# A change to a kernel

A Trainium2 kernel in raw Bass. Each change is traced through the code before it is run; then its result is given, and at the end why.

## The inputs

From the reference program:

~~~python
kernel_name = 'mk_flamingo_gated_d2_seqx_r8_79eb75'
~~~

The reference program's inputs, by name, type and shape:

~~~text
x: float32 [16, 128, 256]
ctx_2048: float32 [16, 128, 256]
g_xattn: float32 [2]
g_ffn: float32 [2]
L0_xattn_ssm_kernel: float32 [16, 256]
L0_xattn_D: float32 [16]
L0_ffn_w12: float32 [8, 256, 256]
L0_ffn_w3: float32 [8, 256, 128]
L0_ffn_router_w: float32 [8, 256]
L0_ffn_expert_bias: float32 [8]
L0_ffn_sw1: float32 [1024, 256]
L0_ffn_sw2: float32 [1024, 256]
L0_ffn_sw3: float32 [256, 1024]
L1_ffn_Wr: float32 [32, 256]
L1_ffn_br: float32 [32]
L1_ffn_W1: float32 [32, 128, 256]
L1_ffn_W2: float32 [32, 256, 128]
L1_ffn_Ws1: float32 [256, 256]
L1_ffn_Ws2: float32 [256, 256]
~~~

## The kernel

This version passes the check below. Parts that the changes do not touch are left out, as marked.

~~~python
from contextlib import ExitStack
import concourse.bass as bass
from concourse import mybir
F32 = mybir.dt.float32
F32R = mybir.dt.float32r
BF16 = mybir.dt.bfloat16
ALU = mybir.AluOpType
ACT = mybir.ActivationFunctionType
AX_X = mybir.AxisListType.X
P = 128
NB = 16
D = 256
T = NB * P
NH0, HD0 = 16, 8
NH1, HD1 = 16, 16
# ... lines 16 to 19 left out
SCALE1 = HD1 ** -0.5
ROUTE_SCALE = 2.5
BLK = 512
# ... lines 23 to 27 left out
S = 4
# ... lines 29 to 32 left out
        ins.then_inc(self.sem, by)
        self.n += by
        return self.n
def ap_of(view, offset, dims):
    return bass.AP(view.tensor, view.offset + offset, [list(view.ap[0])] + dims)
def build(nc, x, ctx_win, k_blk, v_rows, g_x, g_f, kpad, d_skip, wu0, rw0, eb0, wu1, rw1, br1,
          ident_c, anti_c, identb_c, causal_c, out):
    top = ExitStack()
    with top:
        def sb(name, shape, dt=F32, ctx=top):
# ... lines 43 to 51 stand in the diff
        rstd = sb("rstd", [P, NB])
        ident = sb("ident", [P, P])
        tg = sb("tg", [P, 4])
        router = {tag: (sb(f"router_{tag}", [P, 2, E]), sb(f"router_bias_{tag}", [P, E])) for tag, E in (("f0", E0), ("f1", E1))}
        mhalf = sb("mhalf", [P, NB])
        vpe = sb("vpe", [P, NB])
        nmean = sb("neg_mean", [P, NB])
        nshift = sb("neg_mean_scaled", [P, NB])
        gates0 = nc.dram_tensor("gates0", (E0, T), F32, kind="Internal").ap()
        gates1 = nc.dram_tensor("gates1", (E1, T), F32, kind="Internal").ap()
# ... lines 62 to 72 left out
        def keep_clock(pe, bank_, n):
            for _ in range(n):
                pe.matmul(bank_[:, 0:P], ident[:], ident[:], start=True, stop=True)
        deviation_sems = {p: (sem(f"{p}_moments"), sem(f"{p}_var_ready"), sem(f"{p}_rstd_ready")) for p in ("a", "f0", "c", "f1")}
        shift_sems = {p: (sem(f"{p}_mean_negated"), sem(f"{p}_shift_ready")) for p in ("a", "c")}
        shift_sems["f0"] = shift_sems["f1"] = shift_sems["a"]
        SHIFT0 = {"a": 0, "c": 0, "f0": 2, "f1": 3}
        def part_of(phase, part):
            first = BPB if phase == "a" else 2 * BPB
            return slice(first, NB) if part else slice(0, first)
        def variances(dve, phase, part):
            moments_made, ready, _ = deviation_sems[phase]
            bs = part_of(phase, part)
# ... lines 86 to 88 left out
            dve.wait_ge(moments_made, part + 1)
            dve.tensor_scalar(vpe[:, bs], mv[:, bs, 1], EPS, None, ALU.add).then_inc(ready, 1)
        def deviations(pool, phase, part):
            _, ready, done = deviation_sems[phase]
            bs = part_of(phase, part)
            pool.wait_ge(ready, part + 1)
            pool.tensor_tensor(rstd[:, bs], vpe[:, bs], mhalf[:, bs], ALU.pow).then_inc(done, 1)
        def negated(dve, phase, part):
            bs = part_of(phase, part)
            dve.tensor_scalar(nmean[:, bs], mv[:, bs, 0], -1.0, None, ALU.mult).then_inc(shift_sems[phase][0], 1)
        def shifts(pool, phase, part):
            bs = part_of(phase, part)
            pool.wait_ge(shift_sems[phase][0], SHIFT0[phase] + part + 1)
            pool.wait_ge(deviation_sems[phase][2], part + 1)
# ... lines 103 to 112 left out
        def feed_forward(tag, E, U, gated, wu, gates, tgcol, route, final):
# ... lines 114 to 118 left out
            KP_ = 2 * U
            NK = 2 * KP_
# ... lines 121 to 139 left out
            s_lgc = sem(f"{tag}_logits_copied")
# ... lines 141 to 155 left out
            s_yd = sem(f"{tag}_y_done")
# ... lines 157 to 166 left out
            prep = bk(3)
            def out_turned(pe, p, s, i, dst):
# ... lines 169 to 171 left out
                for j in (2 * i, 2 * i + 1):
                    for c in range(2):
                        last = pe.transpose(dst[:, (j % 2) * D + c * P:(j % 2) * D + (c + 1) * P],
                                            mem.out_scaled[:, s, c, j * P:(j + 1) * P], ident[:])
                last.then_inc(s_ot, 1)
            def out_added(dve, p, s, i, src):
# ... lines 178 to 181 left out
                dve.tensor_tensor(xv, src, xv, ALU.add).then_inc(s_xa, 1)
# ... lines 183 to 186 left out
            def acc(s):
                return bank[2 + s]
            def where(K):
                Nu, s = K // 2, K % 2
                if final and K >= NK - 4:
                    Nu, s = NK // 2 - 2 + K % 2, (K - NK + 4) // 2
# ... lines 193 to 200 left out
            def spread_bank(j):
                return bk((2, 0, 1, 3)[j])
# ... lines 203 to 225 left out
            def w_hi(act, Nu):
# ... lines 227 to 229 left out
                act.activation(mem.whi[:, Nu % S, 0:WC], mem.wraw[:, Nu % S, 0:WC], ACT.Copy).then_inc(s_wh, 1)
            def w_lo(eng, Nu):
                eng.wait_ge(s_wh, Nu + 1)
                eng.tensor_tensor(mem.wlo[:, Nu % S, 0:WC], mem.wraw[:, Nu % S, 0:WC], mem.whi[:, Nu % S, 0:WC].bitcast(F32),
                                  ALU.subtract).then_inc(s_wo, 1)
            def y_lo(eng, K):
                eng.wait_ge(s_yh, K + 1)
                eng.tensor_tensor(mem.ylo[:, K % S, :], mem.y[:, K % S, :], mem.yhi[:, K % S, :].bitcast(F32),
                                  ALU.subtract).then_inc(s_yl, 1)
            def router_hi(act):
                act.wait_ge(s_rl, 64)
                act.activation(rwh[:].rearrange("p c e -> p (c e)"), rwf[:].rearrange("p c e -> p (c e)"), ACT.Copy).then_inc(s_rw, 1)
            def router_lo(dve):
                dve.wait_ge(s_rw, 1)
                dve.tensor_tensor(rwl[:], rwf[:], rwh[:].bitcast(F32), ALU.subtract).then_inc(s_rw, 1)
            def rows_of(m):
                return (mem.xn_early if gated and m < 2 else mem.xn)[:, m % 2]
            def normed_row(act, m, j):
                b = m * BPB + j
                act.wait_ge(shift_sems[tag][1], SHIFT0[tag] + 1)
                last = act.activation(rows_of(m)[:, j, :], X[:, b, :], ACT.Identity, bias=nshift[:, b:b + 1], scale=rstd[:, b:b + 1])
                if j == BPB - 1:
                    last.then_inc(s_n, 1)
            def transposed(pe, m, c, dst):
                pe.wait_ge(s_n, m + 1)
                for j in range(BPB):
                    last = pe.transpose(dst[:, j * P:(j + 1) * P], rows_of(m)[:, j, c * P:(c + 1) * P], ident[:])
                last.then_inc(s_t, 1)
            def x_hi(act, m, c, src):
                act.wait_ge(s_t, 2 * m + c + 1)
                act.activation(mem.xh[m // 2][:, c, m % 2 * BLK:(m % 2 + 1) * BLK], src, ACT.Copy).then_inc(s_h, 1)
            def x_lo(dve, m, c, src):
                dve.wait_ge(s_h, 2 * m + c + 1)
                tok = slice(m % 2 * BLK, (m % 2 + 1) * BLK)
                dve.tensor_tensor(mem.xl[m // 2][:, c, tok], src, mem.xh[m // 2][:, c, tok].bitcast(F32), ALU.subtract).then_inc(s_l, 1)
            def logits_t(pe, m, dst):
                pe.wait_ge(s_l, 2 * m + 2)
                tok = slice(m % 2 * BLK, (m % 2 + 1) * BLK)
# ... lines 268 to 273 left out
            def logits_t_copy(act, m, src):
# ... lines 275 to 277 left out
                act.activation(lts, src[0:E, :], ACT.Copy).then_inc(s_lc, 1)
            def logits(pe, m, dst):
                pe.wait_ge(s_lc, m + 1)
                for j in range(BPB):
                    last = pe.transpose(dst[:, j * E:(j + 1) * E], lts[:, j * P:(j + 1) * P], ident[0:E, 0:E])
                last.then_inc(s_lg, 1)
            def logits_copy(dve, m, src):
# ... lines 285 to 287 left out
                rt.logits(dve, src[:, 0:BPB * E].rearrange("p (b e) -> p b e", e=E),
                          slice((m % 2) * BPB, (m % 2 + 1) * BPB), s_lgc)
            def sync(sp):
                def gate_rows(K):
# ... lines 292 to 297 left out
                    if j >= S + SPREAD:
                        sp.wait_ge(s_gu if gated else s_yd, j - S + 1)
# ... lines 300 to 304 left out
                for K in range(NK):
# ... lines 306 to 312 left out
                    if not final and K == NK - 16:
                        attention_loads(sp)
                if final:
                    rows = out.rearrange("(b p) d -> p b d", p=P)
                    for i in range(8):
                        sp.wait_ge(s_xa, i + 1)
                        sp.dma_start(rows[:, 2 * i:2 * i + 2, :], X[:, 2 * i:2 * i + 2, :]).then_inc(s_fin, 16)
# ... lines 320 to 331 left out
            def scalar(act):
                def hidden(K):
                    act.wait_ge(s_hg, K + 1)
                    if gated:
                        if K >= S:
                            act.wait_ge(s_yd, K - S + 1)
                        act.activation(mem.r[:, K % S, :], bk(2 * K % 3), ACT.Silu).then_inc(s_ac, 1)
                    else:
                        act.activation(mem.r[:, K % S, :], bk(K % 3), ACT.Relu).then_inc(s_ac, 1)
# ... lines 341 to 345 left out
                def y_hi(K):
                    if gated:
                        act.wait_ge(s_yd, K + 1)
                    elif shared(K):
                        act.wait_ge(s_sq, K + 1)
                    else:
                        act.wait_ge(s_yd, nth_routed(K) + 1)
                    if K >= S:
                        act.wait_ge(s_od, K - S + 1)
                    act.activation(mem.yhi[:, K % S, :], mem.y[:, K % S, :], ACT.Copy).then_inc(s_yh, 1)
                def out_scaled(p, s):
                    act.wait_ge(s_od, NK - 2 + 2 * s if final and p > 0 else p * KP_ + KP_ - 1 + s)
                    if p > 0:
                        act.wait_ge(s_ot, 2 * s + 2)
                    for c in range(1 if final and p > 0 and s > 0 else 2):
                        last = act.activation(mem.out_scaled[:, s, c, :], acc(s)[:, c, :], ACT.Copy, scale=tg[:, tgcol:tgcol + 1])
                    last.then_inc(s_os, 1)
                def sigmoid(p):
                    act.wait_ge(s_lgc, 2 * p + 2)
# ... lines 365 to 367 left out
                def gates_t_copy(m):
# ... lines 369 to 371 left out
                    act.activation(gts[:, m % 2, :], prep[0:E, :], ACT.Copy).then_inc(s_gc, 1)
# ... lines 373 to 375 left out
                for K in range(NK):
# ... lines 377 to 410 left out
                    if not final:
                        attention_ahead_act(act, NK - K)
                for K in range(NK - LY, NK):
# ... lines 414 to 418 left out
            def vector(dve):
                def gated_y(K):
# ... lines 421 to 430 left out
                    dve.tensor_tensor(mem.y[:, K % S, :], bk((2 * K + 1) % 3), (mem.r if shared(K) else mem.y)[:, K % S, :],
                                      ALU.mult).then_inc(s_yd, 1)
                def squared_y(K):
# ... lines 434 to 443 left out
                    dve.tensor_tensor(mem.y[:, K % S, :], mem.y[:, K % S, :], gate, ALU.mult).then_inc(s_yd, 1)
                def residual(p, s, i, src):
                    out_added(dve, p, s, i, src)
                def normed(m):
# ... lines 448 to 450 left out
                    for j in range(BPB):
                        b = m * BPB + j
                        last = dve.tensor_scalar(rows_of(m)[:, j, :], X[:, b, :], mv[:, b, 0:1], rstd[:, b:b + 1],
                                                 ALU.subtract, ALU.mult)
# ... lines 455 to 474 left out
                for K in range(NK):
# ... lines 476 to 525 left out
                for K in range(NK - LY, NK):
                    y_lo(dve, K)
                if final:
                    for i in range(2):
                        residual(1, 0, i, bk(i))
                    dve.wait_ge(s_od, NK)
                    dve.wait_ge(s_ot, 4)
                    dve.tensor_scalar(mem.out_scaled[:, 1, 1, :], acc(1)[:, 1, :], tg[:, tgcol:tgcol + 1], None, ALU.mult).then_inc(s_oh, 1)
                    for i in range(2):
                        residual(1, 1, i, bk(2 + i))
            def tensor(pe):
                def h_half(K, a):
                    Nu, p, n, s = where(K)
                    o = bk((2 * K + a) % 3) if gated else bk(K % 3)
                    xs = slice(s * BLK, (s + 1) * BLK)
                    m = 0
                    for c in range(2):
                        wc = slice(a * D + c * P, a * D + (c + 1) * P)
                        for w_, x_ in ((mem.whi, mem.xh), (mem.whi, mem.xl), (mem.wlo, mem.xh)):
                            last = pe.matmul(o, w_[:, Nu % S, wc], x_[p][:, c, xs], start=(m == 0), stop=(m == 5))
                            m += 1
                    return last
                def h_prod(K):
                    pe.wait_ge(s_wo, where(K)[0] + 1)
                    if gated:
                        if K >= 2:
                            pe.wait_ge(s_yd, K - 1)
# ... lines 553 to 558 left out
                    else:
                        if K >= 3:
                            pe.wait_ge(s_ac, K - 2)
                        if 0 <= K - 2 * NS - 4 < 3:
                            pe.wait_ge(s_yd, K - 2 * NS - 3)
                        h_half(K, 0).then_inc(s_hg, 1)
                def o_prod(K):
# ... lines 566 to 575 left out
                    for c in range(2):
                        wc = slice(WC - D + c * P, WC - D + (c + 1) * P)
                        for m, (w_, y_) in enumerate(((mem.whi, mem.yhi), (mem.whi, mem.ylo), (mem.wlo, mem.yhi))):
                            last = pe.matmul(acc(s)[:, c, :], w_[:, Nu % S, wc], y_[:, K % S, :],
                                             start=(n == 0 and m == 0), stop=(n == U - 1 and m == 2), skip_group_check=True)
                    last.then_inc(s_od, 1)
                def gates_t(m):
# ... lines 583 to 585 left out
                    for j in range(BPB):
                        last = pe.transpose(prep[0:E, j * P:(j + 1) * P], gt[:, (m % 2) * BPB + j, :], ident[:])
                    last.then_inc(s_gT, 1)
                def gate_spread(K):
# ... lines 590 to 595 left out
                    for j in range(BPB):
                        row = gt[:, s * BPB + j, n - NS:n - NS + 1].broadcast_to((P, P))
                        last = pe.transpose(spread_bank(nth_routed(K))[:, j * P:(j + 1) * P], row, ident[:])
# ... lines 599 to 606 left out
                    tail.out_rows(pe, NB - 1)
                for K in range(1 if gated else 2, LA):
                    h_prod(K)
                for K in range(NK):
                    if K + LA < NK:
                        h_prod(K + LA)
                    if GATES_T[0] == K and not gated:
                        gates_t(0)
                    if gated and K == 0:
                        for j in range(2, 4):
# ... lines 617 to 624 stand in the diff
                        pe.wait_ge(s_xa, 4)
                        for i in range(2):
                            out_turned(pe, 1, 0, i, bk(i))
                    if K in prep_at:
                        m, stage = prep_at[K]
                        if stage == "t0":
                            if m == 2:
                                pe.wait_ge(s_gc, 2)
                                if SPREAD:
                                    pe.wait_ge(s_yd, SPREAD)
                            else:
                                pe.wait_ge(s_lgc, 3)
# ... lines 637 to 657 left out
                    if not final:
                        attention_ahead_pe(pe, NK - K)
                if final:
                    for i in range(2):
                        out_turned(pe, 1, 1, i, bk(2 + i))
# ... lines 663 to 667 left out
            F.s_l, F.s_lc, F.s_lgc, F.s_rw, F.s_wo, F.s_os = s_l, s_lc, s_lgc, s_rw, s_wo, s_os
# ... lines 669 to 679 left out
        class Route0:
# ... lines 681 to 692 left out
            def logits(self, dve, src, bs, ready):
                dve.tensor_copy(self.lg[:, bs, :], src).then_inc(ready, 1)
            def gates(self, dve):
                def step(ins):
                    dve.wait_ge(self.st.sem, self.st.up(ins))
                step(dve.tensor_tensor(self.pd[:, :, 0:E0], self.sc[:], self.bias[:].unsqueeze(1).broadcast_to((P, 2 * BPB, E0)), ALU.add))
# ... lines 699 to 701 left out
                step(dve.tensor_reduce(self.sm[:], self.wt[:], AX_X, ALU.add))
                step(dve.tensor_scalar(self.sm[:], self.sm[:], 1e-9, None, ALU.add))
                step(dve.reciprocal(self.rc[:], self.sm[:]))
            def scaled(self, dve, ready):
                dve.tensor_tensor(self.gt[:], self.wt[:], self.rc[:].unsqueeze(2).broadcast_to((P, 2 * BPB, E0)),
                                  ALU.mult).then_inc(ready, 1)
        class Route1:
# ... lines 709 to 726 left out
            def logits(self, dve, src, bs, ready):
                dve.tensor_tensor(self.lg[:, bs, :], src, self.bias[:].unsqueeze(1).broadcast_to((P, BPB, E1)), ALU.add).then_inc(ready, 1)
            def gates(self, dve):
# ... lines 730 to 756 left out
                step(dve.tensor_reduce(self.sm[:], self.wt[:], AX_X, ALU.add))
                step(dve.tensor_scalar(self.sm[:], self.sm[:], 1e-20, None, ALU.add))
                step(dve.reciprocal(self.rc[:], self.sm[:]))
                step(dve.tensor_tensor(self.wt[:], self.wt[:], self.rc[:].unsqueeze(2).broadcast_to((P, 2 * BPB, E1)), ALU.mult))
            def scaled(self, dve, ready):
                dve.tensor_scalar(self.gt[:], self.wt[:], ROUTE_SCALE, None, ALU.mult).then_inc(ready, 1)
        def context_stage():
            A = Stage()
            pa = ExitStack()
            NG, NQ = NB // BPB, NB
            WIN, COLS, KR = 16, 52, 4
            CW = sb("ctx_windows", [P, NG, 4, 2, 16, WIN], ctx=pa)
            KV = sb("pair_products", [P, KR, 2, 16, COLS], ctx=pa)
# ... lines 770 to 794 left out
            x_bank = bk(7)
            REDUCE_AT = {2: 0, 3: 1, 4: 2, 5: 3}
            TURN_AT = {5: 0, 6: 1}
            def acc_bank(b):
                return bk(7 if b >= NB - BPB and b % 2 else 6)[:, 0:D]
            def a_sync(sp):
                xv = x.rearrange("(b p) d -> p b d", p=P)
                def rows(i):
                    sp.dma_start(X[:, 4 * i:4 * i + 4, :], xv[:, 4 * i:4 * i + 4, :]).then_inc(s_x[i], 16)
                def kernel_table(hq):
                    src = bass.AP(kpad.tensor, kpad.offset + 4 * hq * 384, [[1, P], [384, 4], [1, D]])
                    sp.dma_start(TM[:, 4 * hq:4 * hq + 4, :], src).then_inc(s_kt[hq], 16)
# ... lines 807 to 813 left out
                rows(0)
# ... lines 815 to 817 left out
                for i in range(1, NG):
                    rows(i)
                for g in range(1, NG):
                    window_group(g)
                for tag, rw, rbias in (("f0", rw0, eb0), ("f1", rw1, br1)):
# ... lines 823 to 828 left out
            def a_gpsimd(pool):
# ... lines 830 to 832 left out
                def ring_free(q):
# ... lines 834 to 838 left out
                    if q >= KR:
                        pool.wait_ge(s_y, 2 * (q - KR) + 2)
                def pairs(q):
                    ring_free(q)
                    win = CW[:, q // 4, q % 4].rearrange("p c n w -> p (c n w)")
                    dst = KV[:, q % KR].rearrange("p c n e -> p (c n e)")
# ... lines 845 to 853 left out
                pairs(0)
                pairs(1)
# ... lines 856 to 858 left out
                pairs(2)
                pairs(3)
                for q in range(1, NQ + 1):
                    if q + 3 < NQ:
                        pairs(q + 3)
# ... lines 864 to 871 left out
            def a_scalar(act):
                act.dma_start(ident[:], ident_c).then_inc(s_c, 16)
# ... lines 874 to 877 left out
                def q_windows(g, half):
# ... lines 879 to 881 left out
                    src = x_bank.rearrange("p (b h i) -> p h b i", b=BPB, i=HD0)
                    for copy in range(2):
                        last = act.activation(qx[:, g % 2, half, :, :, copy, :], src, ACT.Copy)
                    last.then_inc(s_qx, 1)
                def squares(q):
# ... lines 887 to 891 left out
                    if q >= KR:
                        act.wait_ge(s_y, 2 * (q - KR) + 2)
                    win = CW[:, g, hq].rearrange("p c n w -> p (c n) w")
                    dst = KV[:, q % KR].rearrange("p c n e -> p (c n) e")
                    act.activation(dst[:, :, 0:8], win[:, :, 3:11], ACT.Square).then_inc(s_sq, 1)
                def normed(g):
# ... lines 898 to 901 left out
                    for j in range(BPB):
                        b = BPB * g + j
                        last = act.activation(xn[:, g % 2, j, :], X[:, b, :], ACT.Identity, bias=nshift[:, b:b + 1],
                                              scale=rstd[:, b:b + 1])
# ... lines 906 to 915 left out
                for q in range(NQ - KR):
                    squares(q + KR)
# ... lines 918 to 929 left out
                for m in range(2):
                    for c in range(2):
                        f0.x_hi(act, m, c, x_bank)
                f0.w_hi(act, 1)
                f0.logits_t_copy(act, 0, x_bank)
                f0.logits_t_copy(act, 1, bk(6))
            def a_tensor(pe):
                def turn(g, half):
# ... lines 938 to 940 left out
                    for j in range(BPB):
                        last = pe.transpose(x_bank[:, j * P:(j + 1) * P], xn[:, g % 2, j, half * P:(half + 1) * P], ident[:])
                    last.then_inc(s_xt, 1)
                def convolve(g, hq, half):
# ... lines 945 to 953 left out
                    for hh in range(4):
                        h = 4 * hq + hh
                        o = ap_of(bank[n % 3][:, hh // 2, :], 256 * (hh % 2), [[64, BPB], [1, COLS]])
                        def moving(c):
                            return KV[:, q % KR, c, 4 * hh:4 * hh + 4, :]
# ... lines 959 to 964 left out
                def reduce(b):
# ... lines 966 to 969 left out
                    if b in (NB - BPB, NB - BPB + 1):
                        pe.wait_ge(f0.s_lgc, 2)
                    for half in range(2):
                        for k in range(4):
                            last = pe.matmul(acc_bank(b)[:, half * P:(half + 1) * P], Z[:, g % 2, half, j, k, :], ident[:],
                                             start=(k == 0), stop=(k == 3), is_transpose=True, skip_group_check=True)
# ... lines 976 to 978 left out
                keep_clock(pe, bk(6), 16)
                for g in range(NG):
                    for r in range(8):
# ... lines 982 to 989 left out
                        if g == NG - 1:
# ... lines 991 to 994 left out
                            if 1 <= r <= 4:
                                f0.transposed(pe, (r - 1) // 2, (r - 1) % 2, x_bank)
                            if r == 5:
                                pe.wait_ge(f0.s_rw, 2)
                                f0.logits_t(pe, 0, x_bank)
                            if r == 6:
                                pe.wait_ge(s_xd, NB - BPB)
                                f0.logits_t(pe, 1, bk(6))
                                f0.logits(pe, 0, x_bank)
                            if r == 7:
                                pe.wait_ge(f0.s_lc, 2)
                                f0.logits(pe, 1, bk(6))
                A.reduce = reduce
            def a_vector(dve):
# ... lines 1009 to 1013 left out
                def table(hq):
                    dve.wait_ge(s_kt[hq], 16)
                    for h in range(4 * hq, 4 * hq + 4):
                        last = dve.scalar_tensor_tensor(TM[:, h, 0:P], anti[:], dbc[:, h:h + 1], TM[:, h, 0:P], ALU.mult, ALU.add)
                    last.then_inc(s_td, 1)
                def weigh(g, hq, half):
                    n = 8 * g + 2 * hq + half
                    dve.wait_ge(s_y, n + 1)
                    if hq == 0:
# ... lines 1023 to 1029 stand in the diff
                        dve.tensor_tensor(ap_of(dst, 1024 * j + 32 * hq, [[8, 4], [P, 5], [1, 8]]),
                                          ap_of(src, 64 * j, [[256, 4], [11, 5], [1, 8]]),
                                          ap_of(q, 16 * j, [[64, 4], [1, 5], [1, 8]]), ALU.mult)
                        last = dve.tensor_tensor(ap_of(dst, 1024 * j + 32 * hq + 5 * P, [[8, 4], [P, 3], [1, 8]]),
                                                 ap_of(src, 64 * j + 30, [[256, 4], [-10, 3], [1, 8]]),
                                                 ap_of(q, 16 * j + 5, [[64, 4], [1, 3], [1, 8]]), ALU.mult)
                    last.then_inc(s_z, 1)
                def residual(b):
                    dve.wait_ge(s_ac, b + 1)
                    dve.scalar_tensor_tensor(X[:, b, :], acc_bank(b), tg[:, 0:1], X[:, b, :], ALU.mult, ALU.add).then_inc(s_xd, 1)
# ... lines 1040 to 1050 left out
                for g in range(NG):
                    for r in range(8):
# ... lines 1053 to 1065 left out
                        if g == NG - 1:
# ... lines 1067 to 1069 left out
                            if 1 <= r <= 4:
                                f0.x_lo(dve, (r - 1) // 2, (r - 1) % 2, x_bank)
                            if r == 5:
                                dve.wait_ge(s_kv, NQ)
                                dve.wait_ge(s_sq, NQ)
                                f0.w_lo(dve, 0)
                            if r == 6:
                                f0.w_lo(dve, 1)
                                f0.logits_copy(dve, 0, x_bank)
                            if r == 7:
                                f0.logits_copy(dve, 1, bk(6))
                A.residual = residual
            A.sync, A.gpsimd, A.scalar, A.vector, A.tensor = a_sync, a_gpsimd, a_scalar, a_vector, a_tensor
            A.s_z, A.s_xd, A.s_sd = s_z, s_xd, s_sd
            A.s_cq, A.s_cg, A.s_kt = s_cq, s_cg, s_kt
            pa.close()
            return A
        f0 = feed_forward("f0", E0, U0, True, wu0, gates0, 2, Route0, False)
        ctx = context_stage()
        mem.wraw = sb("w_raw", [P, S, 768])
        mem.whi = sb("w_hi", [P, S, 768], F32R)
        mem.wlo = sb("w_lo", [P, S, 768], F32R)
        mem.r = sb("activated", [P, S, BLK])
# ... lines 1093 to 1099 stand in the diff
        KM = sb("k_blocks_sb", [P, KLR, 4 * P])
        K1 = sb("k_blocks_hi", [P, KR, 4 * P], F32R)
# ... lines 1102 to 1108 stand in the diff
        s_kl = ctx.s_cq + ctx.s_cg[0:2]
        s_vl = [ctx.s_cg[2], ctx.s_kt[0]]
        LOADED = 16
        s_cc = sem("c_causal_loaded")
        s_k1 = sem("c_k_hi_ready")
        s_k2 = sem("c_k_lo_ready")
        s_n = sem("c_normed")
        s_hi = sem("c_x_hi")
        s_lo = sem("c_x_lo")
        s_xt = sem("c_x_t")
# ... lines 1119 to 1141 stand in the diff
            if b >= 2:
                act.wait_ge(s_lo, b - 1)
            act.activation(xc[:, b % 2, :], X[:, b, :], ACT.Identity, bias=nshift[:, b:b + 1],
                           scale=rstd[:, b:b + 1]).then_inc(s_n, 1)
        def query_hi(act, b):
# ... lines 1147 to 1174 stand in the diff
            load_values(sp, 1)
        def attention_ahead_act(act, left):
            if left in (12, 11, 4):
# ... lines 1178 to 1184 stand in the diff
        def attention_ahead_pe(pe, left):
            if left in (8, 5):
                query_turned(pe, {8: 0, 5: 1}[left])
# ... lines 1188 to 1195 stand in the diff
        mem.xn = sb("xn_f", [P, 2, BPB, D])
        mem.G = sb("gate_rows", [P, S, BLK])
        f1 = feed_forward("f1", E1, U1, False, wu1, gates1, 3, Route1, True)
        def attention():
            C = Stage()
            nmax = sb("max", [P, DR, 4])
            Ds = mem.y[:, 0:DR].rearrange("p s (h k) -> p s h k", k=P)
            PT = mem.r
            oT = sb("o_t", [P, 4, P])
            rden = sb("rden", [P, NH1])
            ov = sb("o_norm", [P, D])
            table = sb("exp_table", [P, 1])
            s_m = sem("c_max")
            s_d = sem("c_shifted")
            s_tt = sem("c_turned")
            s_e = sem("c_exp")
            s_oe = sem("c_out_t_copied")
            s_ot = sem("c_out_ready")
            s_rc = sem("c_inverse_ready")
# ... lines 1215 to 1245 stand in the diff
                pe.wait_ge(s_e, n + 1)
                if t == 0:
                    pe.wait_ge(s_vl[b % 2], LOADED + 16 * (b // 2 + 1))
                    if b > 0:
                        pe.wait_ge(s_oe, b)
                for g in range(4):
                    last = pe.matmul(o_bank[32 * g:32 * g + 32, t * P:(t + 1) * P], V[:, b % 2, 4 * t + g, :],
                                     PT[:, n % PR, g * P:(g + 1) * P], start=True, stop=True, skip_group_check=True)
                last.then_inc(s_pv, 1)
            def out_rows(pe, b):
                pe.wait_ge(s_oe, b + 1)
                if b > 0:
                    pe.wait_ge(s_sc, b)
                for t in range(4):
                    last = pe.transpose(row_bank[:, t * P:(t + 1) * P], oT[:, t, :], ident[:])
                last.then_inc(s_ot, 1)
# ... lines 1262 to 1267 stand in the diff
            def out_copy(act, b):
                act.wait_ge(s_pv, 4 * b + 4)
                if b > 0:
                    act.wait_ge(s_ot, b)
                act.activation(oT[:].rearrange("p t q -> p (t q)"), o_bank, ACT.Copy).then_inc(s_oe, 1)
            def inverse(dve, b):
                dve.wait_ge(s_ot, b + 1)
                dve.reciprocal(rden[:], row_bank.rearrange("p (h d) -> p h d", d=32)[:, :, HD1]).then_inc(s_rc, 1)
            def scaled(dve, b):
                dve.wait_ge(s_rc, b + 1)
                dve.tensor_tensor(ov[:].rearrange("p (h d) -> p h d", d=HD1),
                                  row_bank.rearrange("p (h d) -> p h d", d=32)[:, :, 0:HD1],
                                  rden[:].unsqueeze(2).broadcast_to((P, NH1, HD1)), ALU.mult).then_inc(s_sc, 1)
            def residual(dve, b):
                dve.wait_ge(s_sc, b + 1)
                dve.scalar_tensor_tensor(X[:, b, :], ov[:], tg[:, 1:2], X[:, b, :], ALU.mult, ALU.add).then_inc(s_xd, 1)
            def moments(dve, b):
                dve.wait_ge(s_xd, b + 1)
                dve.bn_stats(stats[:, b, :], X[:, b, :]).then_inc(s_sd, 1)
            def last_rows(dve):
                inverse(dve, NB - 1)
                scaled(dve, NB - 1)
                residual(dve, NB - 1)
                moments(dve, NB - 1)
            tail.out_copy, tail.values, tail.out_rows = out_copy, values, out_rows
# ... lines 1293 to 1309 stand in the diff
                        deviations(pool, "c", 1)
                        shifts(pool, "c", 1)
                    if n == 4 * 10:
                        deviations(pool, "f1", 0)
                        shifts(pool, "f1", 0)
                    if n >= NQ - 2:
                        f1.w_lo(pool, n - NQ + 2)
            def c_tensor(pe):
                pe.wait_ge(f0.s_os, 4)
                f0.out_turned(pe, 1, 0, 0, o_bank)
                f0.out_turned(pe, 1, 0, 1, row_bank)
                for n in range(NQ):
                    b, t = n // 4, n % 4
                    turned(pe, n)
                    if n + 2 < NQ:
# ... lines 1325 to 1327 left out
                    if n < NQ - 1:
# ... lines 1329 to 1332 left out
                    if n == 51:
                        pe.wait_ge(f1.s_l, 2)
                    if n == 55:
                        pe.wait_ge(f1.s_lgc, 1)
# ... lines 1337 to 1340 left out
                    if n in (50, 58):
                        pe.wait_ge(f1.s_l, {50: 1, 58: 3}[n])
                    if n == 54:
                        pe.wait_ge(f1.s_lc, 1)
                    if t == 2 and b > 0:
                        out_rows(pe, b - 1)
                    if n in (48, 56):
                        pe.wait_ge(s_sc, b - 1)
                        f1.transposed(pe, b // 2 - 6, 0, row_bank)
                    if n in (49, 57):
                        pe.wait_ge(s_qt, b + 2)
                        f1.transposed(pe, b // 2 - 6, 1, x_bank)
                    if n == 52:
                        pe.wait_ge(s_sc, b - 1)
                        pe.wait_ge(f1.s_rw, 2)
                        f1.logits_t(pe, 0, row_bank)
                    if n == 54:
                        pe.wait_ge(s_qt, b + 2)
                        f1.logits(pe, 0, x_bank)
                    if n == 60:
                        f1.logits_t(pe, 1, x_bank)
                    if n == 62:
                        f1.logits(pe, 1, x_bank)
            def c_scalar(act):
                def probs(n):
# ... lines 1366 to 1372 stand in the diff
                        out_copy(act, b - 1)
                    probs(n)
                    if t == 0 and b > 0 and b + 1 < NB:
                        query_copy(act, b + 1)
                    if n in (49, 57):
                        f1.x_hi(act, b // 2 - 6, 0, row_bank)
                    if n in (50, 58):
                        f1.x_hi(act, b // 2 - 6, 1, x_bank)
                    if n in (53, 61):
                        f1.logits_t_copy(act, b // 2 - 6, {53: row_bank, 61: x_bank}[n])
                    if 42 <= n < 50:
                        f1.normed_row(act, (n - 42) // 4, (n - 42) % 4)
                    if n == 40:
# ... lines 1386 to 1393 stand in the diff
                        query_hi(act, b + 3)
# ... lines 1395 to 1406 stand in the diff
                f0.out_added(dve, 1, 0, 0, o_bank)
                for n in range(NQ):
                    b, t = n // 4, n % 4
                    if n + 1 < NQ:
                        maxima(n + 1)
                    if t == 3 and b > 0:
                        inverse(dve, b - 1)
                    if t == 0 and b > 1:
                        moments(dve, b - 2)
                    if n + 1 < NQ:
# ... lines 1417 to 1423 left out
                    if n in (50, 58):
                        f1.x_lo(dve, b // 2 - 6, 0, row_bank)
                    if n in (51, 59):
                        f1.x_lo(dve, b // 2 - 6, 1, x_bank)
                    if n in (55, 63):
                        f1.logits_copy(dve, b // 2 - 6, x_bank)
# ... lines 1430 to 1432 left out
                    if n == 30:
                        f1.constants(dve)
                    if n == 44:
                        f1.router_lo(dve)
                    if n == 4 * 10 - 2:
                        dve.wait_ge(s_sd, 2 * BPB)
                        variances(dve, "f1", 0)
                        negated(dve, "f1", 0)
# ... lines 1441 to 1444 left out
        with nc.Block() as block:
            @block.sync
            def _(sp):
# ... lines 1448 to 1450 left out
                f1.sync(sp)
            @block.gpsimd
            def _(pool):
# ... lines 1454 to 1456 left out
                f1.gpsimd(pool)
            @block.tensor
            def _(pe):
# ... lines 1460 to 1462 left out
                f1.tensor(pe)
            @block.scalar
            def _(act):
# ... lines 1466 to 1468 left out
                f1.scalar(act)
            @block.vector
            def _(dve):
                ctx.vector(dve)
                f0.vector(dve)
                att.vector(dve)
                f1.vector(dve)
def kernel(**inputs):
    import numpy as np
    import concourse.bacc as bacc
    from concourse.bass_utils import run_bass_kernel_spmd
    a = {k: np.asarray(v) for k, v in inputs.items()}
    x = a["x"].reshape(T, D)
    c = a["ctx_2048"].reshape(T, D)
# ... lines 1483 to 1492 stand in the diff
    values = values.reshape(NB, P, NH1 * 32)
    kpad = np.zeros((NH0, 384), np.float32)
    kpad[:, P - 1:P - 1 + D] = a["L0_xattn_ssm_kernel"]
    def chunks(w):
        return w.T.reshape(2, P, P).transpose(1, 0, 2).reshape(P, 2 * P)
    sw1, sw2, sw3 = a["L0_ffn_sw1"], a["L0_ffn_sw2"], a["L0_ffn_sw3"]
    w12, w3 = a["L0_ffn_w12"], a["L0_ffn_w3"]
    wu0 = [np.concatenate([chunks(sw1[s:s + P]), chunks(sw2[s:s + P]), sw3[:, s:s + P].T], 1) for s in range(0, 1024, P)]
    wu0 += [np.concatenate([chunks(w12[e][:P]), chunks(w12[e][P:]), w3[e].T], 1) for e in range(E0)]
    W1, W2, Ws1, Ws2 = a["L1_ffn_W1"], a["L1_ffn_W2"], a["L1_ffn_Ws1"], a["L1_ffn_Ws2"]
    wu1 = [np.concatenate([chunks(Ws1[s:s + P]), Ws2[:, s:s + P].T], 1) for s in range(0, 256, P)]
    wu1 += [np.concatenate([chunks(W1[e]), W2[e].T], 1) for e in range(E1)]
    p = np.arange(P)
    bf16 = mybir.dt.np(BF16)
    arrays = {
        "x": x, "ctx_win": windows, "k_blk": blocks, "v_rows": values,
        "g_x": a["g_xattn"], "g_f": a["g_ffn"], "kpad": kpad, "d_skip": a["L0_xattn_D"],
        "wu0": np.stack(wu0), "rw0": a["L0_ffn_router_w"].T, "eb0": a["L0_ffn_expert_bias"],
        "wu1": np.stack(wu1), "rw1": a["L1_ffn_Wr"].T, "br1": a["L1_ffn_br"],
        "ident_c": np.eye(P, dtype=np.float32),
        "anti_c": np.ascontiguousarray(np.eye(P, dtype=np.float32)[::-1]),
        "identb_c": np.eye(P, dtype=np.float32).astype(bf16),
        "causal_c": np.tile(np.where(p[None, :] > p[:, None], -1e30, 0.0), (1, 4)).reshape(P, 4, P).astype(bf16),
# ... lines 1516 to 1518 left out
    for name, v in arrays.items():
        v = np.ascontiguousarray(v)
# ... lines 1521 to 1525 left out
    return r.results[0]["out_y"].reshape(NB, P, D)
~~~

## The check

Each version is built for the chip and then run in the instruction-level simulator with its race detector on. The run must end, and the outputs must be finite and agree with the reference within bounds. A version can fail by a data race, a semaphore race, a deadlock, NaN or inf, wrong values, a read of memory that it has not written, or a refusal by the build. The simulator fills memory that was never written with NaN and refuses most reads of bytes that still belong to an earlier tile.

## Change 1, to the kernel above

~~~diff
--- before.py
+++ after.py
@@ -43,9 +43,10 @@
             return ctx.enter_context(nc.sbuf_tensor(name, shape, dt))
         def sem(name):
             return top.enter_context(nc.semaphore(name))
-        bank = [top.enter_context(nc.psum_tensor(f"bank{i}", [P, 2, 512], F32)) for i in range(4)]
+        psum = top.enter_context(nc.psum_tensor("psum", [P, 8, 512], F32))
+        bank = [psum[:, 2 * i:2 * i + 2, :] for i in range(4)]
         def bk(i):
-            return bank[i // 2][:, i % 2, :]
+            return psum[:, i, :]
         X = sb("X", [P, NB, D])
         stats = sb("stats", [P, NB, 6])
         mv = sb("mv", [P, NB, 2])
@@ -617,8 +618,8 @@
                             ctx.reduce(NB - BPB + j)
                     if not final and K == NK - 1:
                         pe.wait_ge(s_ac, NK)
+                        pe.wait_ge(s_yd, NK)
                         tail.scores(pe, 0)
-                        pe.wait_ge(s_yd, NK)
                         tail.scores(pe, 1)
                     o_prod(K)
                     if final and K == NK - 2:
@@ -1023,7 +1024,7 @@
                         dve.wait_ge(s_qx, 2 * g + half + 1)
                         if g >= 2:
                             dve.wait_ge(s_ac, BPB * (g - 1))
-                    src = bank[n % 3][:].rearrange("p a f -> p (a f)")
+                    src = bank[n % 3].rearrange("p a f -> p (a f)")
                     q = qx[:, g % 2, half, 4 * hq:4 * hq + 4].rearrange("p h b d i -> p (h b d i)")
                     dst = Z[:, g % 2, half].rearrange("p b k f -> p (b k f)")
                     for j in range(BPB):
@@ -1093,7 +1094,7 @@
         mem.y = sb("y", [P, S, BLK])
         mem.yhi = sb("y_hi", [P, S, BLK], F32R)
         mem.ylo = sb("y_lo", [P, S, BLK], F32R)
-        KLR, KR, SR, DR, PR = 6, 4, 3, 3, 3
+        KLR, KR, SR, DR, PR = 3, 3, 4, 3, 3
         NQ = 4 * NB
         causal = sb("causal", [P, 4, P], BF16)
         identb = sb("identb", [P, P], BF16)
@@ -1102,7 +1103,7 @@
         K2 = sb("k_blocks_lo", [P, KR, 4 * P], F32R)
         V = sb("v_slot", [P, 2, NH1, 32])
         xc = sb("xn_c", [P, 2, D])
-        xs = sb("xn_split", [P, 2, 4, 2, 64], F32R)
+        xs = sb("xn_split", [P, 2, 4, 4, 2, HD1], F32R)
         Q1 = sb("q_split_t", [P, 2, 4, P], F32R)
         mem.out_scaled = sb("out_scaled", [P, 2, 2, BLK])
         s_sh = shift_sems["c"][1]
@@ -1119,23 +1120,23 @@
         s_qt = sem("c_q_ready")
         s_s = sem("c_scores")
         s_pv = sem("c_quads_done")
-        x_bank = bk(3)
-        def load_keys(sp, n):
-            if n >= KLR:
-                sp.wait_ge(s_k2, n - KLR + 1)
-            sp.dma_start(KM[:, n % KLR, :], k_blk[n]).then_inc(s_kl[n % KLR], 16)
+        x_bank = bk(5)
+        def load_keys(sp, b):
+            if b >= KLR:
+                sp.wait_ge(s_k2, b - KLR + 1)
+            sp.dma_start(KM[:, b % KLR, :], k_blk[b]).then_inc(s_kl[b % KLR], 16)
         def load_values(sp, b):
             if b >= 2:
                 sp.wait_ge(s_pv, 4 * (b - 2) + 4)
             sp.dma_start(V[:, b % 2].rearrange("p h d -> p (h d)"), v_rows[b]).then_inc(s_vl[b % 2], 16)
-        def key_hi(act, n):
-            act.wait_ge(s_kl[n % KLR], LOADED + 16 * (n // KLR + 1))
-            if n >= KR:
-                act.wait_ge(s_s, n - KR + 1)
-            act.activation(K1[:, n % KR, :], KM[:, n % KLR, :], ACT.Copy).then_inc(s_k1, 1)
-        def key_lo(pool, n):
-            pool.wait_ge(s_k1, n + 1)
-            pool.tensor_tensor(K2[:, n % KR, :], KM[:, n % KLR, :], K1[:, n % KR, :].bitcast(F32),
+        def key_hi(act, b):
+            act.wait_ge(s_kl[b % KLR], LOADED + 16 * (b // KLR + 1))
+            if b >= KR:
+                act.wait_ge(s_s, 4 * (b - KR) + 4)
+            act.activation(K1[:, b % KR, :], KM[:, b % KLR, :], ACT.Copy).then_inc(s_k1, 1)
+        def key_lo(pool, b):
+            pool.wait_ge(s_k1, b + 1)
+            pool.tensor_tensor(K2[:, b % KR, :], KM[:, b % KLR, :], K1[:, b % KR, :].bitcast(F32),
                                ALU.subtract).then_inc(s_k2, 1)
         def query_normed(act, b):
             act.wait_ge(s_sh, b // (2 * BPB) + 1)
@@ -1147,28 +1148,30 @@
             act.wait_ge(s_n, b + 1)
             if b >= 2:
                 act.wait_ge(s_xt, b - 1)
-            act.activation(xs[:, b % 2, :, 0, :], xc[:, b % 2, :].rearrange("p (q f) -> p q f", q=4),
+            act.activation(xs[:, b % 2, :, :, 0, :], xc[:, b % 2, :].rearrange("p (q h f) -> p q h f", q=4, h=4),
                            ACT.Copy).then_inc(s_hi, 1)
         def query_lo(pool, b):
             pool.wait_ge(s_hi, b + 1)
-            pool.tensor_tensor(xs[:, b % 2, :, 1, :], xc[:, b % 2, :].rearrange("p (q f) -> p q f", q=4),
-                               xs[:, b % 2, :, 0, :].bitcast(F32), ALU.subtract).then_inc(s_lo, 1)
+            pool.tensor_tensor(xs[:, b % 2, :, :, 1, :], xc[:, b % 2, :].rearrange("p (q h f) -> p q h f", q=4, h=4),
+                               xs[:, b % 2, :, :, 0, :].bitcast(F32), ALU.subtract).then_inc(s_lo, 1)
+        def query_bank(b):
+            return bk(3 if b < 2 else 5)
         def query_turned(pe, b):
             pe.wait_ge(s_lo, b + 1)
             if b > 0:
                 pe.wait_ge(s_qt, b)
             for t in range(4):
-                last = pe.transpose(x_bank[:, t * P:(t + 1) * P],
-                                    xs[:, b % 2, t].rearrange("p s f -> p (s f)").bitcast(F32), ident[:])
+                last = pe.transpose(query_bank(b)[:, t * P:(t + 1) * P],
+                                    xs[:, b % 2, t].rearrange("p h s f -> p (h s f)").bitcast(F32), ident[:])
             last.then_inc(s_xt, 1)
         def query_copy(act, b):
             act.wait_ge(s_xt, b + 1)
             if b >= 2:
                 act.wait_ge(s_s, 4 * (b - 1))
-            act.activation(Q1[:, b % 2].rearrange("p t q -> p (t q)"), x_bank, ACT.Copy, scale=SCALE1).then_inc(s_qt, 1)
+            act.activation(Q1[:, b % 2].rearrange("p t q -> p (t q)"), query_bank(b), ACT.Copy, scale=SCALE1).then_inc(s_qt, 1)
         def attention_loads(sp):
-            for n in range(KLR):
-                load_keys(sp, n)
+            for b in range(KLR):
+                load_keys(sp, b)
             sp.dma_start(causal[:], causal_c).then_inc(s_cc, 16)
             sp.dma_start(identb[:], identb_c).then_inc(s_cc, 16)
             load_values(sp, 0)
@@ -1178,7 +1181,7 @@
                 query_normed(act, {12: 0, 11: 1, 4: 2}[left])
             if left in (11, 10, 3):
                 query_hi(act, {11: 0, 10: 1, 3: 2}[left])
-            if left in (9, 8, 7, 6):
+            if left in (9, 8):
                 key_hi(act, 9 - left)
             if left in (6, 3):
                 query_copy(act, {6: 0, 3: 1}[left])
@@ -1188,8 +1191,8 @@
         def attention_ahead_pool(pool):
             query_lo(pool, 0)
             query_lo(pool, 1)
-            for n in range(KR):
-                key_lo(pool, n)
+            for b in range(2):
+                key_lo(pool, b)
             query_lo(pool, 2)
         mem.xh.append(sb("x_hi_last", [P, 2, T // 2], F32R))
         mem.xl.append(sb("x_lo_last", [P, 2, T // 2], F32R))
@@ -1215,31 +1218,39 @@
             s_sc = sem("c_out_scaled")
             s_xd = sem("c_residual")
             s_sd = sem("c_moments_done")
-            def s_bank(n):
-                return bk(n % SR)
+            def s_tile(n, h):
+                return psum[:, h, (n % SR) * P:(n % SR + 1) * P]
+            def s_quad(n):
+                return psum[:, 0:4, (n % SR) * P:(n % SR + 1) * P]
             o_bank, row_bank = bk(6), bk(7)
-            def turn_bank(n):
-                return bk(4 + n % 2)
+            turn_bank = bk(4)
             def exp_table(act):
                 act.activation(table[:], tg[:, 0:1], ACT.Exp)
             def scores(pe, n):
                 b, t = n // 4, n % 4
                 if n == 0:
                     pe.wait_ge(s_cc, 32)
+                    pe.wait_ge(s_qt, 2)
                 if n >= SR:
                     pe.wait_ge(s_d, n - SR + 1)
-                pe.matmul(s_bank(n), identb[:], causal[:].rearrange("p h k -> p (h k)"), start=True, stop=False)
-                pe.wait_ge(s_k2, n + 1)
+                for h in range(4):
+                    pe.matmul(s_tile(n, h), identb[:], causal[:, h, :], start=True, stop=False, skip_group_check=True)
                 if t == 0:
+                    pe.wait_ge(s_k2, b + 1)
                     pe.wait_ge(s_qt, b + 1)
-                pe.matmul(s_bank(n), Q1[:, b % 2, t, :], K1[:, n % KR, :], start=False, stop=False)
-                pe.matmul(s_bank(n), Q1[:, b % 2, t, :], K2[:, n % KR, :], start=False, stop=True).then_inc(s_s, 1)
+                for part in (K1, K2):
+                    for h in range(4):
+                        rows = slice(32 * h, 32 * h + 32)
+                        last = pe.matmul(s_tile(n, h), Q1[rows, b % 2, t, :],
+                                         part[rows, b % KR, t * P:(t + 1) * P], start=False, stop=(part is K2),
+                                         skip_group_check=True)
+                last.then_inc(s_s, 1)
             def turned(pe, n):
                 pe.wait_ge(s_d, n + 1)
-                if n >= 2:
-                    pe.wait_ge(s_e, n - 1)
+                if n >= 1:
+                    pe.wait_ge(s_e, n)
                 for g in range(4):
-                    last = pe.transpose(turn_bank(n)[:, g * P:(g + 1) * P], Ds[:, n % DR, g, :], ident[:])
+                    last = pe.transpose(turn_bank[:, g * P:(g + 1) * P], Ds[:, n % DR, g, :], ident[:])
                 last.then_inc(s_tt, 1)
             def values(pe, n):
                 b, t = n // 4, n % 4
@@ -1262,6 +1273,7 @@
             def banks_read(pe, s):
                 if s == 0:
                     pe.wait_ge(s_e, NQ)
+                    pe.wait_ge(f1.s_lgc, 2)
                 else:
                     pe.wait_ge(s_oe, NB)
                     pe.wait_ge(s_sc, NB)
@@ -1293,17 +1305,17 @@
             tail.last_rows, tail.banks_read, tail.s_sd = last_rows, banks_read, s_sd
             tail.scores, tail.exp_table = scores, exp_table
             def c_sync(sp):
-                for n in range(KLR, NQ):
-                    load_keys(sp, n)
-                    if n % 4 == 0 and n // 4 >= 2:
-                        load_values(sp, n // 4)
+                load_values(sp, 2)
+                for b in range(3, NB):
+                    load_keys(sp, b)
+                    load_values(sp, b)
                 for Nu in range(S):
                     f1.weights(sp, Nu)
             def c_gpsimd(pool):
                 for n in range(NQ):
                     b, t = n // 4, n % 4
-                    if n + KR < NQ:
-                        key_lo(pool, n + KR)
+                    if t == 1 and b + 2 < NB:
+                        key_lo(pool, b + 2)
                     if t == 3 and b + 3 < NB:
                         query_lo(pool, b + 3)
                     if n == 4:
@@ -1366,7 +1378,7 @@
                     act.wait_ge(s_tt, n + 1)
                     if n >= PR:
                         act.wait_ge(s_pv, n - PR + 1)
-                    act.activation(PT[:, n % PR, :], turn_bank(n), ACT.Exp).then_inc(s_e, 1)
+                    act.activation(PT[:, n % PR, :], turn_bank, ACT.Exp).then_inc(s_e, 1)
                 for n in range(NQ):
                     b, t = n // 4, n % 4
                     if t == 0 and b > 0:
@@ -1386,8 +1398,8 @@
                         f1.router_hi(act)
                     if n >= NQ - 4:
                         f1.w_hi(act, n - NQ + 4)
-                    if n + KR < NQ:
-                        key_hi(act, n + KR)
+                    if t == 1 and b + 2 < NB:
+                        key_hi(act, b + 2)
                     if t == 2 and b + 3 < NB:
                         query_normed(act, b + 3)
                     if t == 3 and b + 3 < NB:
@@ -1395,12 +1407,12 @@
             def c_vector(dve):
                 def maxima(n):
                     dve.wait_ge(s_s, n + 1)
-                    dve.tensor_reduce(nmax[:, n % DR, :], s_bank(n).rearrange("p (h k) -> p h k", k=P), AX_X, ALU.max).then_inc(s_m, 1)
+                    dve.tensor_reduce(nmax[:, n % DR, :], s_quad(n), AX_X, ALU.max).then_inc(s_m, 1)
                 def shifted(n):
                     dve.wait_ge(s_m, n + 1)
                     if n >= DR:
                         dve.wait_ge(s_tt, n - DR + 1)
-                    dve.tensor_tensor(Ds[:, n % DR], s_bank(n).rearrange("p (h k) -> p h k", k=P),
+                    dve.tensor_tensor(Ds[:, n % DR], s_quad(n),
                                       nmax[:, n % DR, :].unsqueeze(2).broadcast_to((P, 4, P)), ALU.subtract).then_inc(s_d, 1)
                 maxima(0)
                 shifted(0)
@@ -1483,10 +1495,7 @@
     windows = c.reshape(4, BPB, NH0, HD0, D)[:, :, :, (5 + np.arange(16)) % HD0, ::-1].reshape(4, BPB, 4, 4, 16, 2, P)
     windows = windows.transpose(0, 6, 2, 5, 3, 1, 4).reshape(4, P, 4, 512)
     heads = c.reshape(NB, P, 4, 4, HD1).transpose(0, 2, 3, 4, 1)
-    blocks = np.zeros((NB, 4, 2, 4, HD1, 4, P), np.float32)
-    for h in range(4):
-        blocks[:, :, :, h, :, h, :] = heads[:, :, None, h]
-    blocks = blocks.reshape(NB * 4, P, 4 * P)
+    blocks = np.stack([heads, heads], axis=3).transpose(0, 2, 3, 4, 1, 5).reshape(NB, P, 4 * P)
     values = np.zeros((NB, P, NH1, 32), np.float32)
     values[:, :, :, :HD1] = c.reshape(NB, P, NH1, HD1)
     values[:, :, :, HD1] = 1.0
~~~

### Trace

1. The diff, hunk by hunk.
   - One `psum` tensor `[P, 8, 512]` replaces four; `bank` and `bk` become views of it.
   - In f0's tail, the `s_yd` wait moves ahead of `scores(0)`.
   - `weigh` drops a `[:]`.
   - `KLR, KR, SR` go from 6, 4, 3 to 3, 3, 4.
   - `xs` becomes `[P,2,4,4,2,16]`.
   - `x_bank` moves from bank 3 to bank 5. Keys are handled per block b, and `query_bank` is new.
   - The ahead lists shrink to key blocks 0 and 1.
   - `scores` now writes four row-tiled products into banks 0 to 3, at column slot `n % SR`. `turn_bank` becomes bank 4 alone.
   - `banks_read` gains `f1.s_lgc`.
   - `c_sync`, `c_gpsimd` and `c_scalar` handle the keys per block.
   - `maxima` and `shifted` read `s_quad(n)`.
   - The host packs `blocks` densely.

2. PSUM size and views. 8 × 512 × 4 = 16 KiB per partition, which is all of PSUM, as the four old tensors were. `bank[i]` covers banks 2i and 2i+1, so the old mapping is kept. `ap_of` uses `view.offset` and the view's own partition step, so a sliced view works. SBUF shrinks by 6 + 2 + 2 KiB from KM, K1 and K2, and `xs` stays at 256 elements per split slot pair.

3. Are the values right? Host `heads` is (NB, q, h, f, p). The stack gives (NB, q, h, s, f, p), and the transpose gives (NB, h, s, f, q, p), so the partition is 32h + 16s + f and the column is qP + p. `query_turned` flattens `p h s f`, which gives the same partition order. Rows 32h to 32h+31 of Q1 meet the same rows of `part`, summing (hi + lo) with K1 and then K2. The layouts match, and the row starts 0/32/64/96 are the tile rows that the Trainium skill's TensorE page allows.

4. Accumulation bits. `start=True` for slot n clears the bits of the whole bank h. Earlier slots in that bank belong to finished groups, because PE runs in program order. Within one `scores(n)`, each h has its own bank, so there is one open group per bank. Different row tiles write different banks, so the row-tile rule is kept. Sums are right.

5. Key ring. `key_hi(b+2)` runs at t = 1.
   - b=0 writes block 2 into slot 2 with no ring wait.
   - b=1 writes block 3 into slot 0 after `s_s >= 4`, when scores 0 to 3 are done.
   - b=13 writes block 15 into slot 0 after `s_s >= 52`.

   K2 follows `s_k1`, so it inherits the order. KM block 3 waits `s_k2 >= 1`. The load semaphores are indexed 0 to 2, each at 16 + 16(b//3 + 1). `scores(8)` needs `s_k2 >= 3`, which pool provides at n=1.

6. Can SP stall the keys? `load_values(3)` waits `s_pv >= 8` ahead of `load_keys(4)`. Key 4 is first needed by `scores(16)`, around PE trip 14 if the left-out body of `if n + 2 < NQ` issues `scores(n + 2)`. By then PV 0 to 7 need only scores already made. No cycle shows.

7. One turn bank. `turned(n)` waits `s_e >= n`, so `probs(n-1)` has read bank 4. `probs(4b)` follows `out_copy(b-1)`, which needs `values(4b-1)`. The call site of `values` is left out; a cycle would need a lag of two trips, and the printed lines do not show one.

8. Moved banks. Queries 0 and 1 use bank 3. `scores(0)` now waits `s_qt >= 2`, which closes bank 3, and `s_ac` and `s_yd` at NK close banks 0 to 2. Bank 5 belongs to f0's `acc(0)`; `c_tensor` opens with `pe.wait_ge(f0.s_os, 4)`. At the far end `pe.wait_ge(f1.s_lgc, 2)` guards f1's accumulator against the late logits in bank 5. All are ordered.

9. Who else is in banks 0 to 3 while PE writes scores? Before the change, `bk(n % SR)` gave tile n its own bank, so PE writing n+2 and DVE reading n+1 were in different banks. Now `s_tile(n, h)` is `psum[:, h, (n % SR) * P:...]`, so every n is in all four banks. The waits ahead of `scores(n)` are `s_d >= n - SR + 1`, plus the key and query waits at t = 0. For n = 6 that is `s_d >= 3`, which frees slot 2 only. The preceding `turned(4)` strengthens it to `s_d >= 5`.

10. DVE at that moment: `shifted(4)` has just raised `s_d` to 5. DVE then runs `maxima(5)`, which waits only `s_s >= 6`, met because `scores(5)` was issued a trip earlier. It reads `psum[:, 0:4, 128:256]`, and `shifted(5)` follows on the same columns. PE meanwhile runs four transposes into bank 4 and then `scores(6)` into `psum[:, h, 256:384]`. The columns are disjoint, but banks 0 to 3 and all four quadrants are the same.

11. Does any printed wait order these two? PE would need `s_d >= 6` before `scores(6)`, or DVE would need `s_s >= 7` before `maxima(5)`; neither is printed. Lines 1325 to 1327 are left out, but they are unchanged, and the old rotation over three banks did not need such a wait. The four wide reads last long enough for PE to finish its transposes and reach bank 0. The same pair recurs on middle trips and on the last, `scores(63)` beside `maxima(62)`.

12. Is disjointness by column enough? The Trainium skill's PSUM page says a TensorE write and a VectorE read in one bank and quadrant collide even at disjoint columns, raise an error and give wrong data, and that guards must be by bank and quadrant. The printed kernel elsewhere separates by bank, for example `acc_bank` alternating banks 6 and 7, and the `c` split in the final `out_scaled`. So step 4's clean sums do not cover this.

13. Operands. `s_quad` is a [P, 4, 128] PSUM read across banks in one instruction. `shifted` has one PSUM input and one SBUF input, which is legal. The query split patterns have three free dimensions, which the passing `weigh` also uses.

14. Weighing. Values, key ring, moved banks and tail waits close. The one open finding is the unordered PE write and DVE read in banks 0 to 3, recurring through the attention loop. The forecast is a PSUM bank conflict reported as a race; a pass remains possible if the checker compares only bytes. In that case the riskiest access would be query 2 in bank 5, closed by the `f0.s_os` wait.

Verdict before the run: it fails with a data race (chance of passing: 39 in 100).

### Result

The version failed with a data race.

~~~text
PsumBankConflict: PSUM bank conflict (core 0): DVE READ(psum) and the earlier PE WRITE(psum) both use PSUM bank 0, partitions 0-31, and nothing orders them: the earlier instruction is PE instruction #1639 and engine DVE is only synchronized with PE instructions through #1638.
Prior Instruction I-3121 :  PE Matmult out=[dt.float32@psum_set+128:[[4096, 128], [1, 128]]] in=[dt.bfloat16@causal_set:[[512, 128], [1, 128]], dt.bfloat16@identb_set:[[128, 128], [1, 128]]] start_tensor_calc=True stop_tensor_calc=False tile_size=(128, 128) tile_position=(0, 0) 
Current Instruction I-10738 : DVE TensorReduce wait:S[c_scores]>=1 out=[dt.float32@max_set:[[12, 128], [1, 4]]] in=[dt.float32@psum_set:[[4096, 128], [512, 4], [1, 128]]] op=AluOpType.max axis=AxisListType.X  update:S[c_max]++1
~~~

## Trying a fix

Steps 9 to 12 found this: PE #1639, the first causal matmul of `scores(1)`, meets `maxima(0)`, ordered only through #1638, in bank 0. Each `scores(n)` must wait for `shifted(n - 1)`; in f0's tail, `scores(1)` moves behind `o_prod` so that this wait holds up no product.

~~~diff
--- before.py
+++ after.py
@@ -621,6 +621,7 @@
                         pe.wait_ge(s_yd, NK)
                         tail.scores(pe, 0)
+                    o_prod(K)
+                    if not final and K == NK - 1:
                         tail.scores(pe, 1)
-                    o_prod(K)
                     if final and K == NK - 2:
                         pe.wait_ge(s_xa, 4)
@@ -1232,6 +1233,6 @@
                     pe.wait_ge(s_cc, 32)
                     pe.wait_ge(s_qt, 2)
-                if n >= SR:
-                    pe.wait_ge(s_d, n - SR + 1)
+                if n > 0:
+                    pe.wait_ge(s_d, n)
                 for h in range(4):
                     pe.matmul(s_tile(n, h), identb[:], causal[:, h, :], start=True, stop=False, skip_group_check=True)
~~~

`s_d >= n` puts both reads of tile n-1 before the writes of tile n, and `s_s >= n + 1` puts the reads of tile n after them, so banks 0 to 3 alternate. The new risk is a cycle: `scores(n + 2)` now needs `shifted(n + 1)`, which needs only `scores(n + 1)`, issued a trip earlier, and older turns. Left-out lines could still hide a wait or another bank conflict, but a pass is likely. Chance of passing: 82 in 100.

The patched version passed the check.

The run confirms that the added order passes the check, with the four row-tiled products kept; the patched version was not run on a chip. The patch cures the fault and gives up the overlap of score writes with DVE reads, so the four column slots buy none. Neither hunk was tested alone. "needs only `scores(n + 1)`" is false: at t = 3, `inverse(b - 1)` comes first. "issued a trip earlier" guesses at a left-out call.

## Why change 1 failed

The deciding rule stands in the message and on the Trainium skill's PSUM page: accesses of two engines must be kept apart by bank and quadrant, not by address. In the original kernel `bk(n % SR)` gave each tile its own bank, so a wait on the tile `SR` places back was enough. On a chip an actual overlap would be harmful: the page measured an error and wrong data for this pairing, disjoint columns included.

The trace in hindsight. Steps 9 to 12 decided it, and their rule holds. The pair chosen, `scores(6)` beside `maxima(5)`, leaned on the left-out call `scores(n + 2)`; the one met first is `scores(1)` beside `maxima(0)`, both fully printed.

Step 11: "The four wide reads" is false; step 10 names two reads, `maxima(5)` and `shifted(5)`, each over four banks. How long they last is not shown either, and the finding does not need it. Step 2's "256 elements per split slot pair" is loose: `xs` holds 512 elements per block slot, 256 in each of its hi and lo halves, before and after the change. Step 6's "Key 4 is first needed by `scores(16)`" is false: `key_hi(act, 4)` waits for that load already in trip 9 of `c_scalar`. The load waits for `s_pv >= 8`, through `load_values(3)` ahead of it, and for `s_k2 >= 2`; `key_lo(1)` runs already in `attention_ahead_pool`, and `probs(7)` comes before trip 9 on that engine, so step 6's conclusion is not upset.

Step 7 rested on the left-out call site of `values`. The result settles the doubt in step 14 whether the checker compares only bytes: it compares banks. The failing run said nothing of the key ring, the single turn bank and the moved banks past this point; the patched version keeps them and passed, which agrees with steps 5 to 8.

To carry over. When PSUM tiles that rotated over banks are re-laid as column slots of shared banks, check the producer's next tile against the consumer's current read by bank and quadrant, starting with the very first pair of tiles.
